# A change to a kernel

A Trainium2 kernel in Tile. Each change is traced through the code before it is run; then its result is given, and at the end why.

## The reference

~~~python
import numpy as np
import jax
import jax.numpy as jnp
def _softmax(x, axis=-1):
    return jax.nn.softmax(x, axis=axis)
def _gelu(x):
    return jax.nn.gelu(x, approximate=True)
def _silu(x):
    return jax.nn.silu(x)
def _sigmoid(x):
    return jax.nn.sigmoid(x)
def _layernorm(x, axis=-1, eps=1e-05):
    m = jnp.mean(x, axis=axis, keepdims=True)
    v = jnp.var(x, axis=axis, keepdims=True)
    return (x - m) / jnp.sqrt(v + eps)
def _scatter_add(tgt, idx, src, axis=0):
    return tgt.at[idx].add(src)
def _segment_sum(src, seg, n):
    return jax.ops.segment_sum(src, seg, n)
kernel_name = 'mk_cond_seq_d1_seqx_r2_a43de0'
def setup_inputs(seed: int=0):
    np.random.seed(seed)
    _w = jnp.asarray
    def _rec_inputs():
        import jax
        import jax.numpy as jnp
        _rk = jax.random.key(seed)
        x = 1.648e-05 + 1 * jax.random.normal(jax.random.fold_in(_rk, 1), (16, 512, 512), jnp.float32)
        _lenS = 512 - jax.random.randint(jax.random.fold_in(_rk, 7), (16,), 0, max(1, 512 // 4) + 1, jnp.int32)
        _lenS2 = 512 - jax.random.randint(jax.random.fold_in(_rk, 8), (16,), 0, max(1, 512 // 4) + 1, jnp.int32)
        cond_1024 = 0.00191187 + 0.999416 * jax.random.normal(jax.random.fold_in(_rk, 11), (16, 512), jnp.float32)
        _validS = jnp.arange(512)[None, :] < _lenS[:, None]
        _validS2 = jnp.arange(512)[None, :] < _lenS2[:, None]
        _causal = jnp.tril(jnp.ones((512, 512), dtype=bool))
        mask_BxSxSx11_ik0 = jnp.where(jnp.ones((16, 512, 512, 11), dtype=bool), 0, 1).astype(jnp.int32)
        return (x, cond_1024, mask_BxSxSx11_ik0)
    x, cond_1024, mask_BxSxSx11_ik0 = _rec_inputs()
    def _L0_cond_setup():
        import jax, jax.numpy as jnp
        import numpy as np
        NONGT = 20
        H = 16
        NEG = -9000000000000000.0
        def _gat_attention(self_feat, cond_adj, label_bias, Wq, bq, Wk, bk, Wout, bout):
            B, N, F = self_feat.shape
            ng = min(NONGT, N)
            dh = F // H
            kv = self_feat[:, :ng]
            qh = (self_feat @ Wq.T + bq).reshape(B, N, H, dh)
            kh = (kv @ Wk.T + bk).reshape(B, ng, H, dh)
            aff = jnp.einsum('bnhd,bmhd->bnhm', qh, kh) * (1.0 / np.sqrt(dh))
            mask = cond_adj[:, :, None, :] > 0
            aff = jnp.where(mask, aff, NEG) + label_bias[:, :, None, :]
            w = jax.nn.softmax(aff, axis=-1)
            out_t = jnp.einsum('bnhm,bmf->bnhf', w, kv)
            out = jnp.einsum('bnhf,hgf->bnhg', out_t, Wout) + bout.reshape(H, F // H)
            return out.reshape(B, N, F)
        def _forward(v, q, adj, W_self, b_self, w_bias, b_bias, Wq, bq, Wk, bk, Wout, bout):
            adj_f = adj.astype(jnp.float32)
            exp_v = v
            row_zero = exp_v.sum(-1) == 0
            q_exp = jnp.where(row_zero[..., None], 0.0, q[:, None, :])
            vcq = jnp.concatenate([exp_v, q_exp], axis=-1)
            self_feat = vcq @ W_self.T + b_self
            output = self_feat
            for d in range(2):
                A = adj_f if d == 0 else jnp.swapaxes(adj_f, 1, 2)
                A = A[:, :, :NONGT, :]
                cond = A.sum(-1)
                vb = A @ w_bias + b_bias
                output = output + _gat_attention(self_feat, cond, vb, Wq[d], bq[d], Wk[d], bk[d], Wout[d], bout[d])
            rel = jax.nn.relu(output)
            return exp_v + rel
        key = jax.random.key(seed)
        ks = jax.random.split(key, 8)
        B, N, L, F, Q = (128, 36, 11, 512, 512)
        IN = F + Q
        s = 0.02
        return {'v': jax.random.normal(ks[0], (B, N, F), jnp.float32), 'q': jax.random.normal(ks[1], (B, Q), jnp.float32), 'adj': jax.random.randint(ks[2], (B, N, N, L), 0, 2, jnp.int32), 'W_self': jax.random.normal(ks[3], (F, IN), jnp.float32) * s, 'b_self': jnp.zeros((F,), jnp.float32), 'w_bias': jax.random.normal(ks[4], (L,), jnp.float32) * s, 'b_bias': jnp.zeros((), jnp.float32), 'Wq': jax.random.normal(ks[5], (2, F, F), jnp.float32) * s, 'bq': jnp.zeros((2, F), jnp.float32), 'Wk': jax.random.normal(ks[6], (2, F, F), jnp.float32) * s, 'bk': jnp.zeros((2, F), jnp.float32), 'Wout': jax.random.normal(ks[7], (2, H, F // H, F), jnp.float32) * s, 'bout': jnp.zeros((2, F), jnp.float32)}
    _L0_cond_all = _L0_cond_setup()
    _L0_cond_in = {k: v for k, v in _L0_cond_all.items() if k in ('W_self', 'b_self', 'w_bias', 'b_bias', 'Wq', 'bq', 'Wk', 'bk', 'Wout', 'bout')}
    del _L0_cond_all
    return {'x': x, 'cond_1024': cond_1024, 'mask_BxSxSx11_ik0': mask_BxSxSx11_ik0, 'L0_cond_W_self': _L0_cond_in['W_self'], 'L0_cond_b_self': _L0_cond_in['b_self'], 'L0_cond_w_bias': _L0_cond_in['w_bias'], 'L0_cond_b_bias': _L0_cond_in['b_bias'], 'L0_cond_Wq': _L0_cond_in['Wq'], 'L0_cond_bq': _L0_cond_in['bq'], 'L0_cond_Wk': _L0_cond_in['Wk'], 'L0_cond_bk': _L0_cond_in['bk'], 'L0_cond_Wout': _L0_cond_in['Wout'], 'L0_cond_bout': _L0_cond_in['bout']}
def reference(x, cond_1024, mask_BxSxSx11_ik0, L0_cond_W_self, L0_cond_b_self, L0_cond_w_bias, L0_cond_b_bias, L0_cond_Wq, L0_cond_bq, L0_cond_Wk, L0_cond_bk, L0_cond_Wout, L0_cond_bout):
    import jax
    import jax.numpy as jnp
    def _L0_cond_ref(v, q, adj, W_self, b_self, w_bias, b_bias, Wq, bq, Wk, bk, Wout, bout):
        import jax, jax.numpy as jnp
        import numpy as np
        NONGT = 20
        H = 16
        NEG = -9000000000000000.0
        def _gat_attention(self_feat, cond_adj, label_bias, Wq, bq, Wk, bk, Wout, bout):
            B, N, F = self_feat.shape
            ng = min(NONGT, N)
            dh = F // H
            kv = self_feat[:, :ng]
            qh = (self_feat @ Wq.T + bq).reshape(B, N, H, dh)
            kh = (kv @ Wk.T + bk).reshape(B, ng, H, dh)
            aff = jnp.einsum('bnhd,bmhd->bnhm', qh, kh) * (1.0 / np.sqrt(dh))
            mask = cond_adj[:, :, None, :] > 0
            aff = jnp.where(mask, aff, NEG) + label_bias[:, :, None, :]
            w = jax.nn.softmax(aff, axis=-1)
            out_t = jnp.einsum('bnhm,bmf->bnhf', w, kv)
            out = jnp.einsum('bnhf,hgf->bnhg', out_t, Wout) + bout.reshape(H, F // H)
            return out.reshape(B, N, F)
        def _forward(v, q, adj, W_self, b_self, w_bias, b_bias, Wq, bq, Wk, bk, Wout, bout):
            adj_f = adj.astype(jnp.float32)
            exp_v = v
            row_zero = exp_v.sum(-1) == 0
            q_exp = jnp.where(row_zero[..., None], 0.0, q[:, None, :])
            vcq = jnp.concatenate([exp_v, q_exp], axis=-1)
            self_feat = vcq @ W_self.T + b_self
            output = self_feat
            for d in range(2):
                A = adj_f if d == 0 else jnp.swapaxes(adj_f, 1, 2)
                A = A[:, :, :NONGT, :]
                cond = A.sum(-1)
                vb = A @ w_bias + b_bias
                output = output + _gat_attention(self_feat, cond, vb, Wq[d], bq[d], Wk[d], bk[d], Wout[d], bout[d])
            rel = jax.nn.relu(output)
            return exp_v + rel
        return _forward(v, q, adj, W_self, b_self, w_bias, b_bias, Wq, bq, Wk, bk, Wout, bout)
    x = _L0_cond_ref(x, cond_1024, mask_BxSxSx11_ik0, L0_cond_W_self, L0_cond_b_self, L0_cond_w_bias, L0_cond_b_bias, L0_cond_Wq, L0_cond_bq, L0_cond_Wk, L0_cond_bk, L0_cond_Wout, L0_cond_bout)
    return x
_drawn_inputs = setup_inputs
def setup_inputs(seed=0):
    import zlib
    import numpy as np
    out = dict(_drawn_inputs(seed))
    spreads = {'L0_cond_b_self': (0.0, 0.1),
     'L0_cond_bq': (0.0, 0.1),
     'L0_cond_bk': (0.0, 0.1),
     'L0_cond_bout': (0.0, 0.1)}
    factors = {}
    for name, (base, spread) in spreads.items():
        noise = np.random.default_rng([zlib.crc32(name.encode()), seed]).standard_normal(out[name].shape)
        drawn = base * np.exp(spread * noise) if base else spread * noise
        out[name] = jnp.asarray(drawn.astype(out[name].dtype))
    for name, factor in factors.items():
        out[name] = (out[name] * factor).astype(out[name].dtype)
    return out
~~~

## The kernel

This version passes the check below.

~~~python
from contextlib import ExitStack
import concourse.bass as bass
import concourse.tile as tile
from concourse import mybir
from concourse._compat import with_exitstack
F32 = mybir.dt.float32
I32 = mybir.dt.int32
AF = mybir.ActivationFunctionType
ALU = mybir.AluOpType
AX = mybir.AxisListType
P = 128
NEG = -9000000000000000.0
@with_exitstack
def gat_kernel(
    ctx: ExitStack,
    tc: tile.TileContext,
    xT,
    xn,
    xkvT,
    qT,
    adj,
    wsT,
    b_self,
    b_row,
    w_bias,
    b_bias,
    wq,
    bq,
    wkT,
    bk,
    woT,
    bout,
    out,
):
    nc = tc.nc
    B, F, N = xT.shape
    NG, L = adj.shape[3], adj.shape[4]
    H, DH = 16, 32
    C = F // P
    HL = P // DH
    NT = N // P
    BM = B * NG
    S = 2 * NG
    W = H * S
    J = W // 32
    SCALE = float(1.0 / DH**0.5)
    PSUM = bass.MemoryType.PSUM
    DRAM = bass.MemoryType.DRAM
    const = ctx.enter_context(tc.tile_pool(name="const", bufs=1))
    dram = ctx.enter_context(tc.tile_pool(name="dram", bufs=1, space=DRAM))
    load = ctx.enter_context(tc.tile_pool(name="load", bufs=2))
    sfp = ctx.enter_context(tc.tile_pool(name="sfp", bufs=3))
    msk = ctx.enter_context(tc.tile_pool(name="msk", bufs=2))
    ps_s = ctx.enter_context(tc.tile_pool(name="ps_s", bufs=2, space=PSUM))
    ps_acc = ctx.enter_context(tc.tile_pool(name="ps_acc", bufs=4, space=PSUM))
    ws_v = const.tile([P, C, F], F32, name="ws_v")
    qw = const.tile([P, C, B], F32, name="qw")
    bo = const.tile([P, C], F32, name="bo")
    wb_sb = const.tile([P, L], F32, name="wb_sb")
    bb_sb = const.tile([P, 1], F32, name="bb_sb")
    g0 = const.tile([P, C, W], F32, name="g0")
    cq_d = dram.tile([B, H, 2, NG], F32, name="cq_d")
    vw_d = dram.tile([2, BM, F], F32, name="vw_d")
    bd_d = dram.tile([B, 32, HL, 2, C, DH], F32, name="bd_d")
    g_d = dram.tile([2 * C, P, B - 2, W // 2], F32, name="g_d")
    g1_d = dram.tile([2 * C, P, W // 2], F32, name="g1_d")
    nz_d = dram.tile([B, N], F32, name="nz_d")
    xs, xns, rss, adjs, nzs, sfs, cqs, gs, vds = {}, {}, {}, {}, {}, {}, {}, {}, {}
    adds, fulls, wts, outs, held, sf_ps, conds, prods = {}, {}, {}, [], [None], {}, {}, {}
    def load_x(b):
        xs[b] = load.tile([P, C, N], F32, tag="x", name=f"x{b}", bufs=4)
        nc.sync.dma_start(xs[b], xT[b].rearrange("(c p) n -> p c n", p=P))
    def load_xn(b, h):
        t = xns[b, h] = load.tile([P, 2, F], F32, tag="xn", name=f"xn{b}_{h}")
        nc.sync.dma_start(t, xn[b].rearrange("(p j) f -> p j f", j=4)[:, 2 * h : 2 * h + 2])
    def load_adj(b, h):
        t = adjs[b, h] = load.tile([P, 2, S * L], I32, tag="adj", name=f"adj{b}_{h}", bufs=3)
        nc.sync.dma_start(
            t, adj[b, h * 2 * P : (h + 1) * 2 * P].rearrange("(t p) d m l -> p t (d m l)", p=P)
        )
    def load_cq(b):
        cqs[b] = load.tile([P, H, S], F32, tag="cq", name=f"cq{b}")
        nc.sync.dma_start(
            cqs[b].rearrange("p h m -> p (h m)"),
            cq_d[b : b + 1].rearrange("b h d m -> b (h d m)").partition_broadcast(P),
        )
    def load_keys(b):
        gs[b] = gp.tile([P, C, W], F32, tag="g", name=f"g{b}")
        src = g1_d if b == 1 else g_d[:, :, b - 2]
        nc.sync.dma_start(gs[b].rearrange("p c (a w) -> p (c a) w", a=2), src.rearrange("x p w -> p x w"))
    def load_values(b):
        vds[b] = gp.tile([P, HL, 2, C, DH], F32, tag="vd", name=f"vd{b}")
        for q in range(4):
            nc.sync.dma_start(vds[b][bass.ts(q, 32)], bd_d[b])
    def blocks():
        vv = vw_d.rearrange("d (b m) (e w) -> d b m e w", m=NG, e=HL)
        bb = bd_d.rearrange("b r e i c g -> b r e i (c g)")
        for e in range(HL):
            for i in range(2):
                j = (e * S) // 32 + i
                for d in range(2):
                    lo = max(e * S + d * NG, 32 * j)
                    hi = min(e * S + (d + 1) * NG, 32 * j + 32)
                    if lo < hi:
                        m, r = lo - e * S - d * NG, lo - 32 * j
                        nc.sync.dma_start(bb[:, r : r + hi - lo, e, i], vv[d, :, m : m + hi - lo, e])
    def row_sum(b, j):
        if j == 0:
            rss[b] = msk.tile([P, 4], F32, tag="rs", name=f"rs{b}")
        t = xns[b, j // 2]
        nc.scalar.activation(t[:, j % 2], t[:, j % 2], AF.Identity, accum_out=rss[b][:, j : j + 1])
    def row_mask(b):
        t = msk.tile([P, 4], F32, tag="nz4", name=f"nz4_{b}")
        nc.vector.tensor_scalar(t, rss[b], 0.0, None, ALU.not_equal)
        nc.sync.dma_start(nz_d[b].rearrange("(p j) -> p j", j=4), t)
    def load_nz(b):
        nzs[b] = load.tile([P, N], F32, tag="nz", name=f"nz{b}")
        nc.sync.dma_start(nzs[b], nz_d[b : b + 1].partition_broadcast(P))
    def self_feat(b, fc, half=None):
        if half != 1:
            if fc == 0:
                sfs[b] = sfp.tile([P, C, N], F32, tag="sf", name=f"sf{b}")
            held[0] = ps_acc.tile([P, 512], F32, tag="acc", name=f"ps_sf{b}_{fc}")
        ps = held[0]
        for k in range(C) if half is None else range(2 * half, 2 * half + 2):
            nc.tensor.matmul(
                ps[:, :N], ws_v[:, k, bass.ts(fc, P)], xs[b][:, k],
                start=(k == 0), stop=(k == C - 1),
            )
        if half != 0:
            sf_ps[b, fc] = ps
    def self_copy(b, fc):
        nc.vector.scalar_tensor_tensor(
            sfs[b][:, fc], nzs[b], qw[:, fc, b : b + 1], sf_ps.pop((b, fc))[:, :N], ALU.mult, ALU.add
        )
    def mask_mul(b, h):
        a = adjs[b, h]
        p = prods[b, h] = msk.tile([P, 2 * S, L], F32, tag="prod", name=f"prod{b}_{h}", bufs=1)
        nc.scalar.copy(p.rearrange("p m l -> p (m l)"), a.rearrange("p t m -> p (t m)"))
        nc.gpsimd.tensor_mul(p, p, wb_sb.unsqueeze(1).to_broadcast([P, 2 * S, L]))
    def mask_count(b, h):
        a = adjs.pop((b, h))
        cond = conds[b, h] = msk.tile([P, 2 * S], F32, tag="cond", name=f"cond{b}_{h}")
        nc.vector.tensor_reduce(cond, a.rearrange("p t (m l) -> p (t m) l", l=L), AX.X, ALU.add)
        nc.vector.tensor_scalar(cond, cond, 0.0, NEG, ALU.is_le, ALU.mult)
    def mask_add(b, h):
        nm = 2 * S
        lb = msk.tile([P, nm], F32, tag="lb", name=f"lb{b}_{h}")
        nc.vector.tensor_reduce(lb, prods.pop((b, h)), AX.X, ALU.add)
        add = msk.tile([P, nm], F32, tag="add", name=f"add{b}_{h}")
        nc.vector.scalar_tensor_tensor(add, conds.pop((b, h)), bb_sb, lb, ALU.add, ALU.add)
        adds[b, h] = add.rearrange("p (t m) -> p t m", t=2)
    def full_add(b, nt):
        f = fulls[b, nt] = msk.tile([P, H * S], F32, tag="full", name=f"full{b}_{nt}").rearrange(
            "p (h m) -> p h m", m=S
        )
        nc.gpsimd.tensor_add(
            f, cqs[b], adds[b, nt // 2][:, nt % 2].unsqueeze(1).to_broadcast([P, H, S])
        )
    def scores(b, nt, a, ps):
        g = gs[b].rearrange("p c (a w) -> p c a w", a=2)
        for k in range(C):
            nc.tensor.matmul(
                ps[:, a, : W // 2], sfs[b][:, k, bass.ts(nt, P)], g[:, k, a],
                start=(k == 0), stop=(k == C - 1),
            )
    full = [P, 2, H, NG]
    def weigh(b, nt, ps):
        pw = ps[:, :, : W // 2]
        p4 = pw.rearrange("p a (h m) -> p a h m", m=NG)
        nc.vector.tensor_add(pw, pw, fulls.pop((b, nt)).rearrange("p (a h) m -> p a (h m)", a=2))
        mx = work.tile([P, 2, H], F32, tag="mx", name=f"mx{b}_{nt}")
        nc.vector.tensor_reduce(mx, p4, AX.X, ALU.max)
        s = work.tile(full, F32, tag="s", name=f"s{b}_{nt}", bufs=3)
        nc.vector.tensor_sub(s, p4, mx.unsqueeze(3).to_broadcast(full))
        return s
    def expo(s):
        sw = s.rearrange("p a h m -> p (a h m)")
        nc.scalar.activation(sw, sw, AF.Exp)
    def normal(b, nt, s):
        sm = work.tile([P, 2, H], F32, tag="sm", name=f"sm{b}_{nt}")
        nc.vector.tensor_reduce(sm, s, AX.X, ALU.add)
        nc.vector.reciprocal(sm, sm)
        nc.gpsimd.tensor_mul(s, s, sm.unsqueeze(3).to_broadcast(full))
    def turn(b, nt, s):
        if nt == 0:
            wts[b] = work.tile([P, NT, W], F32, tag="wt", name=f"wt{b}")
        nc.vector.transpose(wts[b][:, nt], s.rearrange("p a h m -> p (a h m)"))
    def attend(b, cs, banks):
        for n, c in enumerate(cs):
            for i in range(2):
                for e in range(HL):
                    j = c * HL * S // 32 + e * S // 32 + i
                    for q in range(4):
                        r = bass.ts(q, 32)
                        nc.tensor.matmul(
                            banks[q][bass.ts(e, DH), bass.ts(n, P)].rearrange("p (t n) -> p t n", t=NT),
                            vds[b][r, e, i, c], wts[b][r, :, bass.ts(j, 32)],
                            start=(i == 0), stop=(i == 1),
                        )
    def quarter(t, q):
        return t.rearrange("p c (t q n) -> p (c t) q n", t=NT, q=4)[:, :, q]
    def finish(b, o, c0, nch, banks):
        c = slice(c0, c0 + nch)
        for q in range(4):
            nc.vector.tensor_add(
                quarter(o[:, c], q), banks[q][:, : nch * P].rearrange("p (a n) -> p a n", n=32),
                quarter(sfs[b][:, c], q),
            )
        for k in range(c0, c0 + nch):
            nc.scalar.activation(o[:, k], o[:, k], AF.Relu, bias=bo[:, k : k + 1])
    def residual(b, c, o):
        nc.gpsimd.tensor_add(o[:, c], o[:, c], xs[b][:, c])
        outs.append((b, c, o))
    def store():
        for b, c, o in outs:
            nc.sync.dma_start(out[b, bass.ts(c, P)], o[:, c])
        outs.clear()
    with tc.tile_pool(name="setup", bufs=1) as sp:
        wq_sb = sp.tile([P, 2, C, F], F32, name="wq_sb")
        wo_sb = sp.tile([P, 2, C, F], F32, name="wo_sb")
        khT = sp.tile([P, 2 * C, BM], F32, name="khT")
        kvT = sp.tile([P, C, BM], F32, name="kvT")
        q_sb = sp.tile([P, C, B], F32, name="q_sb")
        bs_sb = sp.tile([P, C], F32, name="bs_sb")
        bk_sb = sp.tile([P, 2, C], F32, name="bk_sb")
        bq_sb = sp.tile([P, 2, C], F32, name="bq_sb")
        bo_sb = sp.tile([P, 2, C], F32, name="bo_sb")
        bqw = sp.tile([P, 2, C], F32, name="bqw")
        zero = sp.tile([P, F // 2], F32, name="zero")
        bqbd = sp.tile([P, 2, C, DH], F32, name="bqbd")
        with tc.tile_pool(name="setup_k", bufs=1) as sk, tc.manual_schedule():
            ws_q = sk.tile([P, C, F], F32, name="ws_q")
            wk_sb = sk.tile([P, 2, C, F], F32, name="wk_sb")
            xkv = sk.tile([P, C, BM], F32, name="xkv")
            nzk = sk.tile([P, BM], F32, name="nzk")
            rsk = sk.tile([P, BM], F32, name="rsk")
            ones = sk.tile([P, P], F32, name="ones")
            br_sb = sk.tile([P, F], F32, name="br_sb")
            bqt = sk.tile([P, F], F32, name="bqt")
            for k in range(C):
                nc.sync.dma_start(xkv[:, k], xkvT[k * P : (k + 1) * P])
                nc.sync.dma_start(ws_v[:, k], wsT[k * P : (k + 1) * P])
            nc.sync.dma_start(q_sb, qT.rearrange("(c p) b -> p c b", p=P))
            nc.sync.dma_start(ws_q, wsT[F:].rearrange("(c p) f -> p c f", p=P))
            for sb, src in ((bs_sb, b_self), (bk_sb, bk), (bq_sb, bq), (bo_sb, bout)):
                nc.scalar.dma_start(sb, src)
            nc.scalar.dma_start(wb_sb, w_bias.partition_broadcast(P))
            nc.scalar.dma_start(bb_sb, b_bias.partition_broadcast(P))
            nc.scalar.dma_start(br_sb, b_row.partition_broadcast(P))
            for d in range(2):
                nc.sync.dma_start(wk_sb[:, d], wkT[d].rearrange("(c p) f -> p c f", p=P))
            for d in range(2):
                nc.sync.dma_start(wq_sb[:, d], wq[d].rearrange("(c p) f -> p c f", p=P))
            load_xn(0, 0)
            load_xn(0, 1)
            load_x(0)
            for d in range(2):
                nc.sync.dma_start(wo_sb[:, d], woT[d].rearrange("(c p) f -> p c f", p=P))
            nc.vector.memset(ones, 1.0)
            nc.vector.memset(bqbd, 0.0)
            nc.gpsimd.memset(zero, 0.0)
            for a in range(0, B, 4):
                nc.sync.dma_start(
                    bd_d[a : a + 4].rearrange("b r (e x) i c g -> (b r) e (x i c g)", x=1),
                    zero.unsqueeze(1).to_broadcast([P, HL, F // 2]),
                )
            load_x(1)
            load_adj(0, 0)
            load_adj(0, 1)
            nc.vector.tensor_add(bo, bo_sb[:, 0], bo_sb[:, 1])
            nc.vector.tensor_add(bo, bo, bs_sb)
            nc.gpsimd.tensor_add(rsk, xkv[:, 0], xkv[:, 1])
            for k in range(2, C):
                nc.gpsimd.tensor_add(rsk, rsk, xkv[:, k])
            kv_ps = [ps_acc.tile([P, 512], F32, tag="acc", name=f"ps_kv{fc}") for fc in range(C)]
            for k in range(C):
                for fc in range(C):
                    nc.tensor.matmul(
                        kv_ps[fc][:, :BM], ws_v[:, k, bass.ts(fc, P)], xkv[:, k],
                        start=(k == 0), stop=(k == C - 1),
                    )
            ps = ps_s.tile([P, 2, 512], F32, tag="s", name="ps_nzk")
            nc.tensor.matmul(ps[:, 0, :BM], ones, rsk, start=True, stop=True)
            nc.vector.tensor_scalar(nzk, ps[:, 0, :BM], 0.0, None, ALU.not_equal)
            ps = ps_s.tile([P, 2, 512], F32, tag="s", name="ps_q")
            for fc in range(C):
                for k in range(C):
                    nc.tensor.matmul(
                        ps[:, fc % 2, fc // 2 * B : (fc // 2 + 1) * B], ws_q[:, k, bass.ts(fc, P)],
                        q_sb[:, k], start=(k == 0), stop=(k == C - 1),
                    )
            nc.vector.tensor_copy(
                qw.rearrange("p (i a) b -> p a i b", a=2),
                ps[:, :, : 2 * B].rearrange("p a (i b) -> p a i b", b=B),
            )
            for fc in range(C):
                qp = sk.tile([P, B, NG], F32, tag="qp", name=f"qp{fc}", bufs=2)
                nc.gpsimd.tensor_mul(
                    qp, nzk.rearrange("p (b m) -> p b m", m=NG),
                    qw[:, fc].unsqueeze(2).to_broadcast([P, B, NG]),
                )
                nc.vector.scalar_tensor_tensor(
                    kvT[:, fc], kv_ps[fc][:, :BM], bs_sb[:, fc : fc + 1],
                    qp.rearrange("p b m -> p (b m)"), ALU.add, ALU.add,
                )
            for d in range(2):
                for jc in range(C):
                    ps = ps_acc.tile([P, 512], F32, tag="acc", name=f"ps_k{d}{jc}")
                    for k in range(C):
                        nc.tensor.matmul(
                            ps[:, :BM], wk_sb[:, d, k, bass.ts(jc, P)], kvT[:, k],
                            start=(k == 0), stop=(k == C - 1),
                        )
                    nc.scalar.activation(
                        khT[:, d * C + jc], ps[:, :BM], AF.Identity, bias=bk_sb[:, d, jc : jc + 1],
                    )
                    if d == 1:
                        row_sum(0, jc)
            for d in range(2):
                for c in range(C):
                    nc.vector.scalar_tensor_tensor(
                        bqt, wq_sb[:, d, c], 1.0, br_sb, ALU.mult, ALU.mult,
                        accum_out=bqw[:, d, c : c + 1],
                    )
            nc.vector.tensor_add(bqw, bqw, bq_sb)
            for hl in range(HL):
                nc.vector.tensor_scalar(
                    bqbd[bass.ts(hl, DH), :, :, hl], bqw[bass.ts(hl, DH)], SCALE, None, ALU.mult
                )
            row_mask(0)
            load_nz(0)
            load_xn(1, 0)
            load_xn(1, 1)
        with tc.tile_pool(name="setup_g", bufs=2) as sg, tc.manual_schedule():
            def bias_scores(d):
                ps = ps_acc.tile([P, 512], F32, tag="acc", name=f"ps_c{d}")
                for c in range(C):
                    nc.tensor.matmul(
                        ps[bass.ts(c, DH), :BM], bqbd[:, d, c], khT[:, d * C + c],
                        start=True, stop=True,
                    )
                t = msk.tile([P, H * S], F32, tag="full", name=f"c{d}")[:, :BM]
                nc.scalar.copy(t, ps[:, :BM])
                for c in range(C):
                    nc.scalar.dma_start(
                        cq_d[:, bass.ts(c, HL), d].rearrange("b h m -> h b m"),
                        t[c * DH : c * DH + HL].rearrange("p (b m) -> p b m", m=NG),
                    )
            def values(t, d, half):
                rows = min(P, BM - t * P)
                if half == 0:
                    held[0] = ps_acc.tile([P, 512], F32, tag="acc", name=f"ps_v{t}{d}")
                ps = held[0]
                for k in range(2 * half, 2 * half + 2):
                    nc.tensor.matmul(
                        ps[:rows], kvT[:, k, bass.ds(t * P, rows)], wo_sb[:, d, k],
                        start=(k == 0), stop=(k == C - 1),
                    )
                if half == 1:
                    v = msk.tile([P, H * S], F32, tag="full", name=f"v{t}{d}")[:, :F].rearrange(
                        "p (e c g) -> p e c g", c=C, g=DH
                    )
                    nc.vector.tensor_copy(
                        v[:rows], ps[:rows].rearrange("p (c e g) -> p e c g", c=C, g=DH)
                    )
                    nc.scalar.dma_start(
                        vw_d[d, bass.ds(t * P, rows)], v[:rows].rearrange("p e c g -> p (e c g)")
                    )
            stages = {}
            def keys(fc, d, hg):
                a = hg // 2
                if (fc, a) not in stages:
                    stages[fc, a] = sg.tile([P, B, 2 * HL, 2, NG], F32, tag="st", name=f"st{fc}{a}")
                st = stages[fc, a]
                for half in range(2):
                    ps = ps_s.tile([P, 2, 512], F32, tag="s", name=f"ps_g{fc}{d}{hg}{half}")
                    for i in range(2):
                        r = bass.ts(2 * half + i, DH)
                        nc.tensor.matmul(
                            ps[:, i, :BM], wq_sb[r, d, hg, bass.ts(fc, P)], khT[r, d * C + hg],
                            start=True, stop=True,
                        )
                    to = st[:, :, bass.ds((hg % 2) * HL + 2 * half, 2), d].rearrange("p b h m -> p h b m")
                    of = ps[:, :, :BM].rearrange("p h (b m) -> p h b m", m=NG)
                    if half == 0:
                        nc.scalar.activation(to, of, AF.Copy, scale=SCALE)
                    else:
                        nc.vector.tensor_scalar(to, of, SCALE, None, ALU.mult)
                if d == 1 and hg % 2 == 1:
                    nc.sync.dma_start(
                        g0[:, fc, bass.ts(a, W // 2)], st[:, 0].rearrange("p h d m -> p (h d m)")
                    )
                    nc.sync.dma_start(g1_d[2 * fc + a], st[:, 1].rearrange("p h d m -> p (h d m)"))
                    nc.sync.dma_start(g_d[2 * fc + a], st[:, 2:])
            def self_half(b, fc, half):
                self_feat(b, fc, half)
                if half == 1:
                    self_copy(b, fc)
            other = [(bias_scores, (0,)), (bias_scores, (1,))]
            other += [(self_half, (0, fc, half)) for fc in range(2) for half in range(2)]
            other += [(values, (t, d, half)) for t in range(3) for d in range(2) for half in range(2)]
            other += [(self_half, (0, fc, half)) for fc in range(2, C) for half in range(2)]
            other += [(self_half, (1, fc, half)) for fc in range(C) for half in range(2)]
            order = [(fc, d, 2 * a + i) for fc in range(C) for a in range(2) for d in range(2) for i in range(2)]
            done = 0
            for n, k in enumerate(order):
                keys(*k)
                while done * len(order) < (n + 1) * len(other):
                    f, args = other[done]
                    f(*args)
                    done += 1
                if n == 5:
                    load_cq(0)
                if n == 8:
                    for j in range(4):
                        row_sum(1, j)
                    row_mask(1)
                    load_nz(1)
                if n == 15:
                    load_xn(2, 0)
                    load_xn(2, 1)
                    load_x(2)
                if n == 22:
                    mask_mul(0, 0)
                    mask_count(0, 0)
                    blocks()
                if n == 26:
                    mask_add(0, 0)
                    full_add(0, 0)
    gp = ctx.enter_context(tc.tile_pool(name="gp", bufs=2))
    work = ctx.enter_context(tc.tile_pool(name="work", bufs=2))
    gs[0] = g0
    SF_SLOTS = {0: (0,), 2: (1, 2), 3: (3,)}
    with tc.manual_schedule():
        load_keys(1)
        load_values(0)
        prev = None
        o = None
        banks = None
        for b in range(B):
            def ahead(nt):
                return SF_SLOTS.get(nt, ()) if 0 < b < B - 1 else ()
            for nt in range(NT):
                store()
                if nt == 0:
                    if b > 0 and b + 1 < B:
                        load_keys(b + 1)
                    if b > 0 and b + 2 < B:
                        load_xn(b + 2, 0)
                        load_xn(b + 2, 1)
                if nt == 1 and b + 1 < B:
                    load_adj(b + 1, 0)
                    load_cq(b + 1)
                    if b > 0 and b + 2 < B:
                        load_x(b + 2)
                if nt == 3 and b + 1 < B:
                    load_values(b + 1)
                    load_adj(b + 1, 1)
                if prev is not None:
                    normal(*prev)
                ps = ps_s.tile([P, 2, 512], F32, tag="s", name=f"ps_s{b}_{nt}")
                if nt == 3:
                    for fc in ahead(2)[1:]:
                        self_copy(b + 1, fc)
                    for fc in ahead(3):
                        self_feat(b + 1, fc)
                if nt == 1 and b > 0:
                    banks = [ps_acc.tile([P, 512], F32, tag="acc", name=f"ps_o{b - 1}_{q}") for q in range(4)]
                for a in range(2):
                    if nt in (1, 2) and b > 0:
                        c = 2 * nt - 2 + a
                        attend(b - 1, (c,), [t[:, c * P :] for t in banks])
                    if nt == 2 and a == 1 and b > 0:
                        o = work.tile([P, C, N], F32, tag="o", name=f"o{b - 1}")
                        finish(b - 1, o, 0, C, banks)
                    scores(b, nt, a, ps)
                if nt == 0:
                    mask_mul(b, 1)
                    mask_count(b, 1)
                if nt == 1:
                    mask_add(b, 1)
                if nt == 2 and b + 1 < B:
                    mask_mul(b + 1, 0)
                    mask_count(b + 1, 0)
                if nt == 3 and b + 1 < B:
                    mask_add(b + 1, 0)
                if prev is not None:
                    turn(*prev)
                if nt == 3:
                    for fc in ahead(3):
                        self_copy(b + 1, fc)
                    if b + 2 < B:
                        row_mask(b + 2)
                s = weigh(b, nt, ps)
                expo(s)
                if nt < NT - 1:
                    full_add(b, nt + 1)
                elif b + 1 < B:
                    full_add(b + 1, 0)
                if nt >= 2 and b > 0:
                    residual(b - 1, 2 * nt - 4, o)
                    residual(b - 1, 2 * nt - 3, o)
                if nt != 3:
                    for fc in ahead(nt):
                        self_feat(b + 1, fc)
                    for fc in ahead(nt)[:1]:
                        self_copy(b + 1, fc)
                if b + 2 < B:
                    if 0 < nt < 3:
                        row_sum(b + 2, 2 * nt - 2)
                        row_sum(b + 2, 2 * nt - 1)
                    if nt == 3:
                        load_nz(b + 2)
                prev = (b, nt, s)
        store()
        b = B - 1
        normal(*prev)
        turn(*prev)
        o = work.tile([P, C, N], F32, tag="o", name=f"o{b}")
        first = [ps_acc.tile([P, 512], F32, tag="acc", name=f"ps_o{b}_{q}") for q in range(4)]
        pairs = [ps_s.tile([P, 2, 512], F32, tag="s", name=f"ps_o{b}_{q}_2") for q in range(2)]
        second = [pairs[q // 2][:, q % 2] for q in range(4)]
        for c0, banks in ((0, first), (2, second)):
            attend(b, (c0, c0 + 1), banks)
            finish(b, o, c0, 2, banks)
        for c in range(C):
            if c < 2:
                residual(b, c, o)
            else:
                nc.vector.tensor_add(o[:, c], o[:, c], xs[b][:, c])
                outs.append((b, c, o))
            store()
def kernel(**inputs):
    import numpy as np
    import concourse.bacc as bacc
    from concourse.bass_utils import run_bass_kernel_spmd
    given = {k: np.asarray(v) for k, v in inputs.items()}
    x = given["x"]
    mask = given["mask_BxSxSx11_ik0"]
    w = {k[len("L0_cond_"):]: v for k, v in given.items() if k.startswith("L0_cond_")}
    B, N, F = x.shape
    NG = 20
    def chunked(a):
        return np.moveaxis(a.reshape(*a.shape[:-1], F // P, P), -1, 0)
    host = {
        "xT": x.transpose(0, 2, 1),
        "xn": x,
        "xkvT": x[:, :NG].reshape(B * NG, F).T,
        "qT": given["cond_1024"].T,
        "adj": np.stack([mask[:, :, :NG], mask[:, :NG].transpose(0, 2, 1, 3)], axis=2),
        "wsT": w["W_self"].T,
        "b_self": chunked(w["b_self"]),
        "b_row": w["b_self"].reshape(1, -1),
        "w_bias": w["w_bias"].reshape(1, -1),
        "b_bias": w["b_bias"].reshape(1, 1),
        "wq": w["Wq"],
        "bq": chunked(w["bq"]),
        "wkT": w["Wk"].transpose(0, 2, 1),
        "bk": chunked(w["bk"]),
        "woT": w["Wout"].reshape(2, F, F).transpose(0, 2, 1),
        "bout": chunked(w["bout"]),
    }
    nc = bacc.Bacc("TRN2", target_bir_lowering=False, num_devices=1)
    arrays, args = {}, []
    for name, a in host.items():
        a = np.ascontiguousarray(a)
        arrays[f"in_{name}"] = a
        args.append(nc.dram_tensor(f"in_{name}", a.shape, mybir.dt.from_np(a.dtype), kind="ExternalInput").ap())
    args.append(nc.dram_tensor("out_T", (B, F, N), F32, kind="ExternalOutput").ap())
    with tile.TileContext(nc) as tc:
        gat_kernel(tc, *args)
    r = run_bass_kernel_spmd(nc, [arrays], core_ids=[0])
    return np.ascontiguousarray(np.asarray(r.results[0]["out_T"]).transpose(0, 2, 1))
~~~

## The check

Each version is built for the chip and then run in the instruction-level simulator with its race detector on. The run must end, and the outputs must be finite and agree with the reference within bounds. A version can fail by a data race, a semaphore race, a deadlock, NaN or inf, wrong values, a read of memory that it has not written, or a refusal by the build. The simulator fills memory that was never written with NaN and refuses most reads of bytes that still belong to an earlier tile. Tile gives a tile its slot at its first write; tiles of one tag take their slots in the order in which the code first writes them, while other ready work may be reordered; a deadlock over slots is found when the kernel is built.

## Change 1, to the kernel above

~~~diff
--- before.py
+++ after.py
@@ -109,13 +109,13 @@
             rss[b] = msk.tile([P, 4], F32, tag="rs", name=f"rs{b}")
         t = xns[b, j // 2]
         nc.scalar.activation(t[:, j % 2], t[:, j % 2], AF.Identity, accum_out=rss[b][:, j : j + 1])
-    def row_mask(b):
+    def row_mask(b, queue=nc.sync):
         t = msk.tile([P, 4], F32, tag="nz4", name=f"nz4_{b}")
         nc.vector.tensor_scalar(t, rss[b], 0.0, None, ALU.not_equal)
-        nc.sync.dma_start(nz_d[b].rearrange("(p j) -> p j", j=4), t)
-    def load_nz(b):
+        queue.dma_start(nz_d[b].rearrange("(p j) -> p j", j=4), t)
+    def load_nz(b, queue=nc.sync):
         nzs[b] = load.tile([P, N], F32, tag="nz", name=f"nz{b}")
-        nc.sync.dma_start(nzs[b], nz_d[b : b + 1].partition_broadcast(P))
+        queue.dma_start(nzs[b], nz_d[b : b + 1].partition_broadcast(P))
     def self_feat(b, fc, half=None):
         if half != 1:
             if fc == 0:
@@ -169,16 +169,16 @@
         pw = ps[:, :, : W // 2]
         p4 = pw.rearrange("p a (h m) -> p a h m", m=NG)
         nc.vector.tensor_add(pw, pw, fulls.pop((b, nt)).rearrange("p (a h) m -> p a (h m)", a=2))
-        mx = work.tile([P, 2, H], F32, tag="mx", name=f"mx{b}_{nt}")
+        mx = soft.tile([P, 2, H], F32, tag="mx", name=f"mx{b}_{nt}")
         nc.vector.tensor_reduce(mx, p4, AX.X, ALU.max)
-        s = work.tile(full, F32, tag="s", name=f"s{b}_{nt}", bufs=3)
+        s = soft.tile(full, F32, tag="s", name=f"s{b}_{nt}", bufs=3)
         nc.vector.tensor_sub(s, p4, mx.unsqueeze(3).to_broadcast(full))
         return s
     def expo(s):
         sw = s.rearrange("p a h m -> p (a h m)")
         nc.scalar.activation(sw, sw, AF.Exp)
     def normal(b, nt, s):
-        sm = work.tile([P, 2, H], F32, tag="sm", name=f"sm{b}_{nt}")
+        sm = soft.tile([P, 2, H], F32, tag="sm", name=f"sm{b}_{nt}")
         nc.vector.tensor_reduce(sm, s, AX.X, ALU.add)
         nc.vector.reciprocal(sm, sm)
         nc.gpsimd.tensor_mul(s, s, sm.unsqueeze(3).to_broadcast(full))
@@ -260,11 +260,6 @@
             nc.vector.memset(ones, 1.0)
             nc.vector.memset(bqbd, 0.0)
             nc.gpsimd.memset(zero, 0.0)
-            for a in range(0, B, 4):
-                nc.sync.dma_start(
-                    bd_d[a : a + 4].rearrange("b r (e x) i c g -> (b r) e (x i c g)", x=1),
-                    zero.unsqueeze(1).to_broadcast([P, HL, F // 2]),
-                )
             load_x(1)
             load_adj(0, 0)
             load_adj(0, 1)
@@ -328,8 +323,8 @@
                 nc.vector.tensor_scalar(
                     bqbd[bass.ts(hl, DH), :, :, hl], bqw[bass.ts(hl, DH)], SCALE, None, ALU.mult
                 )
-            row_mask(0)
-            load_nz(0)
+            row_mask(0, nc.scalar)
+            load_nz(0, nc.scalar)
             load_xn(1, 0)
             load_xn(1, 1)
         with tc.tile_pool(name="setup_g", bufs=2) as sg, tc.manual_schedule():
@@ -401,7 +396,6 @@
             other += [(self_half, (0, fc, half)) for fc in range(2) for half in range(2)]
             other += [(values, (t, d, half)) for t in range(3) for d in range(2) for half in range(2)]
             other += [(self_half, (0, fc, half)) for fc in range(2, C) for half in range(2)]
-            other += [(self_half, (1, fc, half)) for fc in range(C) for half in range(2)]
             order = [(fc, d, 2 * a + i) for fc in range(C) for a in range(2) for d in range(2) for i in range(2)]
             done = 0
             for n, k in enumerate(order):
@@ -415,8 +409,14 @@
                 if n == 8:
                     for j in range(4):
                         row_sum(1, j)
-                    row_mask(1)
-                    load_nz(1)
+                    row_mask(1, nc.scalar)
+                    load_nz(1, nc.scalar)
+                if n == 10:
+                    for a in range(0, B, 4):
+                        nc.sync.dma_start(
+                            bd_d[a : a + 4].rearrange("b r (e x) i c g -> (b r) e (x i c g)", x=1),
+                            zero.unsqueeze(1).to_broadcast([P, HL, F // 2]),
+                        )
                 if n == 15:
                     load_xn(2, 0)
                     load_xn(2, 1)
@@ -428,6 +428,7 @@
                 if n == 26:
                     mask_add(0, 0)
                     full_add(0, 0)
+    soft = ctx.enter_context(tc.tile_pool(name="soft", bufs=2))
     gp = ctx.enter_context(tc.tile_pool(name="gp", bufs=2))
     work = ctx.enter_context(tc.tile_pool(name="work", bufs=2))
     gs[0] = g0
@@ -440,7 +441,7 @@
         banks = None
         for b in range(B):
             def ahead(nt):
-                return SF_SLOTS.get(nt, ()) if 0 < b < B - 1 else ()
+                return SF_SLOTS.get(nt, ()) if b + 1 < B else ()
             for nt in range(NT):
                 store()
                 if nt == 0:
@@ -467,6 +468,9 @@
                         self_feat(b + 1, fc)
                 if nt == 1 and b > 0:
                     banks = [ps_acc.tile([P, 512], F32, tag="acc", name=f"ps_o{b - 1}_{q}") for q in range(4)]
+                if nt == 0:
+                    for fc in ahead(0):
+                        self_feat(b + 1, fc)
                 for a in range(2):
                     if nt in (1, 2) and b > 0:
                         c = 2 * nt - 2 + a
@@ -487,11 +491,11 @@
                     mask_add(b + 1, 0)
                 if prev is not None:
                     turn(*prev)
-                if nt == 3:
-                    for fc in ahead(3):
+                if nt in (0, 3):
+                    for fc in ahead(nt):
                         self_copy(b + 1, fc)
-                    if b + 2 < B:
-                        row_mask(b + 2)
+                if nt == 3 and b + 2 < B:
+                    row_mask(b + 2)
                 s = weigh(b, nt, ps)
                 expo(s)
                 if nt < NT - 1:
@@ -501,7 +505,7 @@
                 if nt >= 2 and b > 0:
                     residual(b - 1, 2 * nt - 4, o)
                     residual(b - 1, 2 * nt - 3, o)
-                if nt != 3:
+                if nt == 2:
                     for fc in ahead(nt):
                         self_feat(b + 1, fc)
                     for fc in ahead(nt)[:1]:
~~~

### Trace

1. Hunks, in order.
- `row_mask` and `load_nz` gain `queue=nc.sync`; DRAM tile `nz_d`, tags `nz4` and `nz`.
- `mx`, `s` and `sm` move from pool `work` to pool `soft`, with the same shapes and bufs.
- The zero fill of `bd_d` leaves the `setup_k` block.
- `row_mask(0)` and `load_nz(0)` go to the scalar queue.
- The eight `self_half` entries for item 1 leave `other`.
- `row_mask(1)` and `load_nz(1)` go to the scalar queue, and the `bd_d` fill reappears at `n == 10`.
- `soft` opens before `gp`.
- `ahead` now answers for b = 0 too.
- `self_feat(b + 1, 0)` moves before the scores at nt 0, its copy moves before `weigh`, and the late form is limited to nt 2. Tags `acc` and `sf` are touched.

2. Queue argument. The default `nc.sync` is evaluated at the `def`, after `nc = tc.nc`. Both queues may issue DMAs: the Trainium skill's DMA page puts plain copies from SP and ACT on the hardware descriptor path. Does `load_nz(0)` read `nz_d[0]` before the store lands? That page says issue order does not order two DMAs, so a completion wait is needed. `nz_d` is a pool tile, and Tile tracks the read after write on it and emits the semaphore wait. This holds on either queue.

3. Pool `soft`. The name is bound in the enclosing function before the main loop. `weigh` and `normal` are called only in and after that loop, never in setup; `full_add(0, 0)` at n = 26 uses `msk` and not `soft`. Bytes move from `work` to `soft` without growth. `s` keeps three slots: s(b,nt) is created in `weigh`, then read by `normal` and `turn` one step later, so two are live at most.

4. Moved fill. `zero` is in `sp`, still open through the `setup_g` block, and its memset is in the first block. The fill at n = 10 precedes `blocks()` at n = 22, and the overlapping writes to `bd_d` are ordered by Tile through the tile's history. `load_values(0)` comes later still. No early reader of `bd_d` exists.

5. Self features of item 1, now in the main loop at b = 0. `xs[1]` is loaded by `load_x(1)` in the first block, and `nzs[1]` at n = 8. At nt 0, `self_feat(1,0)` writes one `acc` bank and `self_copy(1,0)` empties it before `weigh`. At nt 2 come fc 1 and 2, with copy 1 at once; at nt 3 copy 2, then `self_feat(1,3)` and its copy. All four chunks exist before `scores(1,0)`. `nz2` takes the slot of `nz0` at the end of nt 3, and the last reader of `nz0` is `self_copy(0,3)` in setup.

6. `acc` slots on a middle trip, b = 5. nt 0 takes one bank for ps_sf6_0, freed by its copy before nt 1. nt 1 takes four for `ps_o4_*`, emptied by `finish` at nt 2 before ps_sf6_1 and ps_sf6_2 are written. nt 3 adds ps_sf6_3. At most four are held and no wait points backwards. `sf` holds items 4, 5 and 6 in three slots. At b = 15, `ahead` is empty, so the drain has its four banks.

7. Pacing in setup. The removal shortens `other`: 2 bias scores, 4 halves of item 0, 12 value halves, 4 more halves, so 22 entries instead of 30. `order` has 4·2·2·2 = 32. The loop `while done * len(order) < (n + 1) * len(other)` therefore yields done = ceil((n+1)·22/32). Do the consumers pinned to fixed n still follow their producers?
- n = 0: done 1. n = 1: 44 against 32, done 2. Both `bias_scores` precede `load_cq(0)` at n = 5.
- `self_half(0,0,0)` is index 2, run at n = 2, and `load_nz(0)` was issued earlier.
- n = 31: 704/32 = 22, so all entries do get issued.

8. The remaining pinned consumer is `blocks()` at n = 22, which reads `vw_d`. BM = 16·20 = 320, so `values` covers t = 0, 1, 2 with 128, 128 and 64 rows. Value halves are indices 6 to 17, with index 6 + 4t + 2d + half. At n = 22 the bound is 23·22 = 506. Done 15 gives 480 < 506, so done is at least 16; done 16 gives 512, which stops. Indices 0 to 15 have been issued. Missing are 16 and 17: `values(2, 1, 0)` and `values(2, 1, 1)`. They are issued at n = 23 (528: done 17) and n = 24 (550: done 18), after `blocks()`. With 30 entries the bound was 690 and done was 22, which covered index 17.

9. What that leaves unread or unwritten. Only `values(2, 1, 1)` executes `nc.scalar.dma_start(vw_d[d, bass.ds(t * P, rows)], ...)` for d = 1, rows 256 to 319. `blocks()` reads `vv[d, :, m : m + hi - lo, e]` for d = 0 and 1 over all b. Row 256 is b = 12, m = 16, so items 12 (m 16 to 19) and 13 to 15 are read for d = 1 with no write before them. Could Tile hold the read back for the later store? A dependency is formed from accesses already traced; a later write becomes a write after read and is made to wait for the copy. Reordering is also no rescue: the block stands under `tc.manual_schedule()`, and any reorder must respect that same edge. The copy takes never-written DRAM bytes.

10. Consequence downstream. `vw_d` is a DRAM tile with no fill, so the bytes are the simulator's NaN. They pass to `bd_d`, then `load_values(12)` and later, then `attend`, so items 12 to 15 would be NaN if the run went on. The first event is the read itself. The late store adds no cycle, since the block copies on the sync queue do not wait for it.

11. Weighing. The queue change, pool `soft`, the moved fill and the new self-feature order all close. The fault is the pacing: shrinking `other` from 30 to 22 pushes the last value store behind the fixed n = 22 read, on every schedule. The forecast is a read of never-written DRAM in `blocks()`; NaN in the outputs is the same fault seen later and ranks second.

Verdict before the run: it reads memory that it has not written, or goes out of bounds (chance of passing: 3 in 100).

### Result

The version produced NaN or inf.

~~~text
NonfiniteError: vw_d_82 has 4608 nan elements, 18.75%
~~~

## Trying a fix

Step 8 found it. In `vw_d_82`, 24576 elements are 16·12·128, the d = 1, e = 0, m 0 to 11 read; 4608 are 36·128, items 13 to 15. `blocks()` must follow `values(2, 1, 1)`, issued at n = 24; moving it keeps the shortened `other`.

~~~diff
--- before.py
+++ after.py
@@ -425,4 +425,5 @@
                     mask_mul(0, 0)
                     mask_count(0, 0)
+                if n == 24:
                     blocks()
                 if n == 26:
~~~

At n = 24 the pacing loop runs before the pinned calls and brings done to 18, so index 17 has stored the last rows of `vw_d` when `blocks()` reads them. The fill at n = 10 still comes first and `load_values(0)` still comes later. No tile or slot is added. The remaining risk is a fault hidden so far in the new self-feature order or pool `soft`; the counts of `acc`, `sf` and `nz` argue against it. Chance of passing: 88 in 100.

The patched version passed the check.

The run confirms the order: with `blocks()` at `n == 24`, after `values(2, 1, 1)`, the version passes; the patched version was not run on a chip. The patch cures the fault, since each copy now has a store traced before it. Placing the value entries earlier in `other` is another place to mend. No run tested the other hunks alone.

## Why change 1 failed

The check states that the simulator fills unwritten memory with NaN. Tile makes a write that the code issues after a read of the same bytes wait for that read, so the late store cannot feed the copy. In the passing kernel, 30 entries gave done 22 at n = 22, past index 17, which protected the same lines. A chip would copy stale DRAM bytes into the values and be harmed too (not run).

The trace in hindsight. The forecast was right about cause and place, but the run reports NaN found in `vw_d`, not a refused read of unwritten memory. Step 8 decided it, and its counts hold.

Step 11 and the verdict miss only the kind of report: the run reports NaN, and finds it in the elements of `vw_d` that the copy reads, not in the outputs. That NaN in the outputs would be the same fault seen later is not refuted.

The result bears out step 9's answer that Tile would not hold the read back for the later store. The patched version keeps the shortened `other`, the moved fill, `soft` and the changed queues, and its pass agrees with steps 2 to 6 for the check.

To carry over. When entries are removed from, added to or moved in a list that a loop paces proportionally, recompute how many have been issued at each fixed index where a consumer stands, and check that its last producer is among them.
